# A change to a kernel

A Trainium2 kernel in raw Bass for eight cores. Each change is traced through the code before it is run; then its result is given, and at the end why.

## The inputs

From the reference program:

~~~python
kernel_name = 'mk_seq_postln_d1_jaxref_1024_541b17'
~~~

The reference program's inputs, by name, type and shape, before any split over the cores:

~~~text
L0_attn_x: float32 [8, 2048, 1024]
L0_attn_ln1_g: float32 [1024]
L0_attn_ln1_b: float32 [1024]
L0_attn_Wk: float32 [1024, 1024]
L0_attn_Wv: float32 [1024, 1024]
L0_attn_Wr: float32 [1024, 1024]
L0_attn_Wo: float32 [1024, 1024]
L0_attn_time_decay: float32 [1024]
L0_attn_time_first: float32 [1024]
L0_attn_mix_k: float32 [1024]
L0_attn_mix_v: float32 [1024]
L0_attn_mix_r: float32 [1024]
L0_attn_ln2_g: float32 [1024]
L0_attn_ln2_b: float32 [1024]
L0_attn_Wfk: float32 [1024, 4096]
L0_attn_Wfv: float32 [4096, 1024]
L0_attn_Wfr: float32 [1024, 1024]
L0_ffn_W_experts: float32 [8, 1024, 1024]
L0_ffn_b_experts: float32 [8, 1024]
L0_ffn_W_router: float32 [8, 1024]
L0_ffn_b_router: float32 [8]
~~~

## The kernel

This version passes the check below. Parts that the changes do not touch are left out, as marked.

~~~python
import numpy as np
import concourse.bass as bass
import concourse.mybir as mybir
from concourse.bass_utils import run_bass_kernel_spmd
F32 = mybir.dt.float32
BF16 = mybir.dt.bfloat16
I32 = mybir.dt.int32
U32 = mybir.dt.uint32
ALU = mybir.AluOpType
ACT = mybir.ActivationFunctionType
AX = mybir.AxisListType
D = 1024
NT = 8
L = 2048
C = 512
NC = L // C
NG = L // 128
F = 4096
E = 8
LNEPS = 1e-5
WKVEPS = 1e-8
ACT_SET_LN_EXP = 6
PAD = 60000.0
NR = 9
REG = 2048
HT = 22
NTILE = 2 * HT
XGR = 6
XTR = 3
RGR = 6
YOR = 4
NW = 5 * NC
def build_nc():
    nc = bass.Bass("TRN2", target_bir_lowering=False)
    def din(name, shape):
        return nc.dram_tensor(name, shape, F32, kind="ExternalInput").ap()
    def dint(name, shape, dt):
        return nc.dram_tensor(name, shape, dt, kind="Internal").ap()
# ... lines 39 to 50 left out
    brouter_h = din("b_router", [1, E])
    out_h = nc.dram_tensor("out", [L, D], F32, kind="ExternalOutput").ap()
# ... lines 53 to 62 left out
    MB = 17536
    CAP = 211808
    A0 = 12288
    cur = [0]
    def size_of(shape, dtype):
        return int(np.prod(shape[1:])) * (2 if dtype == BF16 else 4)
    def const_at(name, shape, dtype):
        off = cur[0]
        cur[0] = (off + size_of(shape, dtype) + 31) & ~31
        assert cur[0] <= A0, (name, cur[0])
        return nc.alloc_sbuf_tensor_at(name, shape, dtype, offset=MB + off)
    def at(name, shape, dtype, off):
        assert A0 + off + size_of(shape, dtype) <= CAP, (name, off)
        return nc.alloc_sbuf_tensor_at(name, shape, dtype, offset=MB + A0 + off)
# ... lines 77 to 82 left out
    iota_f = const_at("iota_f", [128, 128], F32)
    iota_p = const_at("iota_p", [128, 1], F32)
    ident_f = const_at("ident_f", [128, 128], F32)
    ident_b = const_at("ident_b", [128, 128], BF16)
    tri_b = const_at("tri_b", [128, 128], BF16)
    ones_b = const_at("ones_b", [128, 128], BF16)
    ones_f = const_at("ones_f", [1, 128], F32)
    wrt_sb = const_at("wrt_sb", [128, NT * E], F32)
    br_sb = const_at("br_sb", [1, E], F32)
    bexp_sb = const_at("bexp_sb", [E, D], BF16)
    carA = const_at("carA", [128, NT], F32)
    carB = const_at("carB", [128, NT], F32)
    st = [const_at(f"st{i}", [128, 12], F32) for i in range(2)]
    mv = [const_at(f"mv{i}", [128, 2], F32) for i in range(2)]
    ngm = [const_at(f"ngm{i}", [128, 1], F32) for i in range(2)]
# ... lines 98 to 102 left out
    lg = const_at("lg", [128, 8], F32)
# ... lines 104 to 115 left out
    t16 = const_at("t16", [128, 16], F32)
    rwsel = const_at("rwsel", [128, 2], F32)
    rank = const_at("rank", [128, 2], F32)
    ridx = const_at("ridx", [128, 2], F32)
    ridxu = [[const_at(f"ridxu{i}_{r}", [128, 1], U32) for r in range(2)] for i in range(2)]
    rowt = [[const_at(f"rowt{i}_{r}", [128, 4], F32) for r in range(2)] for i in range(2)]
    rwT_b = const_at("rwT_b", [E, 128], BF16)
    cnt = const_at("cnt", [128, 16], F32)
    cnti = const_at("cnti", [128, 16], I32)
    ntl = const_at("ntl", [128, 16], F32)
    inc_ = const_at("inc_", [128, 16], F32)
    ge16 = const_at("ge16", [128, 16], F32)
    gn16 = const_at("gn16", [128, 16], F32)
# ... lines 129 to 152 left out
    XP = C + 2
# ... lines 154 to 175 left out
    x3b = [at(f"x3b{i}", [128, D], BF16, 190496 + 2048 * i) for i in range(2)]
    x3T = at("x3T", [128, D], F32, 194592)
    Wxp = [at(f"Wxp{k}", [128, E * D], BF16, 16384 * k) for k in range(NT)]
    KORD = [4, 5, 6, 0, 1, 2, 3, 7]
    xg = [at(f"xg{i}", [128, D], BF16, 131104 + 2048 * i) for i in range(XGR)]
    xgT = [at(f"xgT{i}", [128, D], BF16, 143392 + 2048 * i) for i in range(XTR)]
    yo = [at(f"yo{i}", [128, D], F32, o) for i, o in enumerate((149536, 153632, 157728, 180256))]
    rg = [at(f"rg{i}", [128, D], F32, o) for i, o in enumerate((163872, 167968, 172064, 176160, 190496, 194592))]
    tabs = [at(f"tabs{r}", [HT, 512], F32, 180256 + 2048 * r) for r in range(2)]
    tabd = [at(f"tabd{r}", [HT, 3 * 128], F32, 184352 + 2048 * r) for r in range(2)]
    bank = [nc.alloc_psum_tensor(f"bank{i}", [128, 512], F32) for i in range(8)]
    Tb = [bank[i].bitcast(BF16) for i in range(2)]
    Tf = [bank[0], bank[1]]
    KB, VB, RB, WB = bank[2], bank[3], bank[4], [bank[6], bank[7]]
    KKB, RRB, FB = [bank[2], bank[3]], [bank[4], bank[5]], [bank[6], bank[7]]
    YB = [[bank[2 + 2 * i], bank[3 + 2 * i]] for i in range(3)]
    def sem(name):
        return nc.alloc_semaphore(name)
    col_ld, wrt_ld, br_ld, bexp_ld = sem("col_ld"), sem("wrt_ld"), sem("br_ld"), sem("bexp_ld")
    const, cdve, ewc, padset = sem("const"), sem("cdve"), sem("ewc"), sem("padset")
# ... lines 196 to 225 left out
    lgm, negs, exs = sem("lgm"), sem("negs"), sem("exs")
    rwds, rwtm, rwts, biasm, biase = (
        sem("rwds"), sem("rwtm"), sem("rwts"), sem("biasm"), sem("biase"))
# ... lines 229 to 238 left out
    def rows_of(h, g):
        return h[g * 128:(g + 1) * 128, :]
    def xtile(g):
        return xr[g - 2] if g in (2, 3) else xl[g % 2]
    def xtile_ld(g):
        return (xl_ld[g], 16) if g < 4 else (xl_ld[g % 2], 16 * (g // 2))
    def xnc(d, o, w):
        return xn[:, d * XP + o: d * XP + o + w]
    def ync(d, o, w):
        return yn[:, d * XP + o: d * XP + o + w]
    def blk(t, d):
        return t[:, d * C:(d + 1) * C]
    def wq(t, kt, o, w):
        return t[:, kt * D + o: kt * D + o + w]
    def halves(t, h):
        return t[:, h * C:(h + 1) * C]
    def u_ff(c, d):
        return 32 + d if c == 0 else 24 + 16 * c + d
    def u_rt(g, h):
        c, i = g // 4, g % 4
        return (48 + 16 * c if c < NC - 1 else 40 + 16 * c) + 2 * i + h
    def stages(c, idx):
        return [(s, 4 * c + i) for i in range(4) for s in (idx - 2 * i - 2,) if 0 <= s <= 4]
    def attn_t(c, d):
        lo = 2 if c == 0 else 0
        if c + 1 < NC and lo <= d < lo + 4:
            return [(c + 1, 2 * (d - lo)), (c + 1, 2 * (d - lo) + 1)]
        return []
    def attn_mix(c, d):
        if c + 1 == NC:
            return []
        if c == 0:
            return [[], [], [0], [1, 2], [3, 4], [5], [6], [7]][d]
        return [[0], [1], [2], [3], [4], [5], [6, 7], []][d]
# ... lines 273 to 276 left out
    def sq_src(h, off, w, n):
        return bass.AP(h.tensor, off, [[w, 128], [128 * w, NT], [1, n]])
    def sq_dst(t, o, n):
        return bass.AP(t, o, [[NT * D, 128], [D, NT], [1, n]])
    def load_xl(e, g):
        if g > 5:
            e.wait_ge(zs, g - 1)
        elif g > 3:
            e.wait_ge(zs, g - 3)
        e.dma_start(xtile(g)[:], rows_of(x_h, g)).then_inc(xtile_ld(g)[0], 16)
    def load_xr(e, g):
        if g > 1:
            e.wait_ge(wev, 2 * (g - 1))
        else:
            e.wait_ge(zs, 3 + g)
        e.dma_start(xr[g % 2][:], rows_of(x_h, g)).then_inc(xr_ld[g % 2], 16)
    def store_x2(e, g):
        e.wait_ge(wev, 2 * (g + 1))
        e.dma_start(rows_of(x2_hbm, g), xw[g % 2][:]).then_inc(x2_st[g % 2], 16)
    def store_z2(e, g):
        e.wait_ge(z2s, g + 1)
        e.dma_start(rows_of(z2_hbm, g), z2[g % 2][:]).then_inc(z2_st[g % 2], 16)
    def sync_prog(e):
        for g in range(4):
            load_xl(e, g)
        e.dma_start(cols[:], cols_h).then_inc(col_ld, 16)
        e.dma_start(wrt_sb[:], wrt_h).then_inc(wrt_ld, 16)
        e.dma_start(br_sb[:], brouter_h).then_inc(br_ld, 16)
        for g in range(4, 6):
            load_xl(e, g)
        e.wait_ge(padset, 2)
        for r in range(2):
            e.dma_start(bass.AP(tab_hbm[r].tensor, 0, [[NR * REG * 4 // 128, 128], [1, NR * REG * 4 // 128]]),
                        padt[:]).then_inc(tab_init[r], 16)
        for c in range(NC + 1):
            for d in range(NT):
# ... lines 313 to 322 left out
                if c == 4 and d == 0:
# ... lines 324 to 327 left out
                    e.dma_start(bass.AP(z2in, 0, [[4 * D, 128], [D, 4], [1, D]]),
                                bass.AP(z2_hbm.tensor, 0, [[D, 128], [128 * D, 4], [1, D]])).then_inc(z2in_ld, 16)
                    e.wait_ge(wfk_ca[1], 16)
                    e.dma_start(sq_dst(wring[1], 0, D), sq_src(wfk_b, D, F, D)).then_inc(ring_ld[1], 16)
# ... lines 332 to 362 left out
    def load_s(e, g):
        if g > 3:
            e.wait_ge(x3p_st[g % 4], 16 * (g // 4))
        e.wait_ge(x2_st[g % 2], 16 * (g // 2 + 1))
        e.dma_start(x3[g % 4][:], rows_of(x2_hbm, g)).then_inc(s_ld[g % 4], 16)
    def load_xh(e, g):
        for h in range(2):
            n = 2 * g + h
            if n > 1:
                e.wait_ge(xas, n - 1)
            e.dma_start(xh[h][:], x_h[g * 128:(g + 1) * 128, h * C:(h + 1) * C]).then_inc(xh_ld[h], 16)
    def store_x3b(e, g):
        e.wait_ge(x3c, g + 1)
        e.dma_start(rows_of(x3b_hbm, g), x3b[g % 2][:]).then_inc(x3b_st[g % 2], 16)
    def store_x3p(e, g):
        e.wait_ge(biase, 2 * (g + 1))
        e.dma_start(rows_of(x3p_hbm, g), x3[g % 4][:]).then_inc(x3p_st[g % 4], 16)
    def load_z2in(e, c):
        e.wait_ge(tp, u_ff(c - 1, 7) + 1)
        for i in range(2):
            e.wait_ge(z2_st[i], 16 * 2 * (c + 1))
        e.dma_start(bass.AP(z2in, 0, [[4 * D, 128], [D, 4], [1, D]]),
                    bass.AP(z2_hbm.tensor, c * C * D, [[D, 128], [128 * D, 4], [1, D]])).then_inc(z2in_ld, 16)
    def ff_sync(e):
        e.wait_ge(womm, 32)
# ... lines 388 to 392 left out
        for c in range(NC):
# ... lines 394 to 404 left out
            else:
                e.wait_ge(rrmm, 32)
                e.wait_ge(exp_ca, 16 * E)
                for k in (4, 5, 6):
                    load_plane(e, k, 0, E)
                load_plane(e, 7, 0, E // 2)
            for i in range(4):
                store_x3b(e, 4 * c + i)
                if i == 3:
                    store_x3p(e, 4 * c)
    def load_plane(e, k, lo, hi):
        e.dma_start(bass.AP(Wxp[k], lo * D, [[E * D, 128], [D, hi - lo], [1, D]]),
                    bass.AP(wexp_b.tensor, lo * D * D + k * 128 * D, [[D, 128], [D * D, hi - lo], [1, D]])
                    ).then_inc(wx_ld[k], 16)
    def moe_sync(e):
        e.wait_ge(ffe, 32)
        for k in range(3):
            load_plane(e, k, 0, E)
        for i in range(1, 4):
            store_x3p(e, 12 + i)
        load_plane(e, 3, 0, E)
        load_plane(e, 7, E // 2, E)
        for t in range(HT):
            e.wait_ge(yev, 2 * (t + 1))
            e.dma_start(y_hbm[t * 128:(t + 1) * 128, :], yo[t % YOR][:]).then_inc(y_st[t % YOR], 16)
        for i in range(YOR):
            e.wait_ge(o_st[i], 16 * sum(1 for t in range(HT, NTILE) if t % YOR == i))
    def pe_attn_t(e, c, d):
        n = 8 * c + d
        if d == 0:
            e.wait_ge(zs, 4 * (c + 1))
        if n > 1:
            e.wait_ge(te, n - 1)
        for i in range(4):
            m = e.transpose(Tb[n % 2][:, i * 128:(i + 1) * 128], z[i][:, d * 128:(d + 1) * 128], ident_b[:])
        m.then_inc(tp, 1)
    def pe_ff_t(e, c, d):
        n = u_ff(c, d)
        if d == 0:
            e.wait_ge(z2in_ld, 16 * (c + 1))
        e.wait_ge(te, n - 1)
        for i in range(4):
            m = e.transpose(Tb[n % 2][:, i * 128:(i + 1) * 128], z2in[:, i * D + d * 128: i * D + d * 128 + 128],
                            ident_b[:])
        m.then_inc(tp, 1)
    def pe_group(e, out, lhs, rhs, n, s, ready=None):
        for kt in range(n):
            if ready is not None:
                e.wait_ge(ready, kt + 1)
            m = e.matmul(out, lhs(kt), rhs(kt), start=(kt == 0), stop=(kt == n - 1))
        m.then_inc(s, 1)
    def pe_wo(e, c, d):
        n = 8 * c + d
        i, h = d // 2, d % 2
        if d == 0:
            e.wait_ge(ws, 8 * (c + 1))
            if c == 0:
                e.wait_ge(wo_ld, 16)
        if n > 1:
            e.wait_ge(wev, n - 1)
        pe_group(e, WB[h][:], lambda kt: wr_[c % 2][:, kt * C + i * 128: kt * C + i * 128 + 128],
                 lambda kt: wq(Wo_sb, kt, h * C, C), NT, womm)
# ... lines 467 to 500 left out
    def pe_stage(e, s, g):
        c = g // 4
        if s == 0:
            e.wait_ge(x3n, g + 1)
            for h in range(2):
                u = u_rt(g, h)
                e.wait_ge(te, u - 1)
                for j in range(4):
                    m = e.transpose(Tf[u % 2][:, j * 128:(j + 1) * 128],
                                    x3[g % 4][:, (4 * h + j) * 128:(4 * h + j + 1) * 128], ident_f[:])
                m.then_inc(tp, 1)
        elif s == 1:
            e.wait_ge(te, u_rt(g, 1) + 1)
            e.wait_ge(rre, 8 * (c + 1))
            if g == 0:
                e.wait_ge(wrt_ld, 16)
                e.wait_ge(br_ld, 16)
            else:
                e.wait_ge(rwts, g)
            for kt in range(NT):
                e.matmul(RRB[1][:, 0:8], x3T[:, kt * 128:(kt + 1) * 128], wrt_sb[:, kt * E:(kt + 1) * E],
                         start=(kt == 0), stop=False)
            e.matmul(RRB[1][:, 0:8], ones_f[0:1, :], br_sb[0:1, :], start=False, stop=True).then_inc(lgm, 1)
        elif s == 2:
            e.wait_ge(rwds, g + 1)
            e.matmul(RRB[1][:, 16:32], tri_b[:], oh[g % 2][:], start=True, stop=False)
            e.matmul(RRB[1][:, 16:32], ones_b[:], cum[:], start=False, stop=True)
            e.transpose(RRB[1][0:8, 128:256], rwd[:], ident_f[:]).then_inc(rwtm, 1)
        else:
            h = s - 3
            e.wait_ge(rwts, g + 1)
            e.wait_ge(rre, 8 * (c + 1))
            if g == 0 and h == 0:
                e.wait_ge(bexp_ld, 16)
            if 2 * g + h:
                e.wait_ge(biase, 2 * g + h)
            e.matmul(RRB[0][:, 0:C], rwT_b[0:E, :], bexp_sb[0:E, h * C:(h + 1) * C],
                     start=True, stop=True).then_inc(biasm, 1)
    def pe_ff(e):
        for c in range(NC):
            for j in range(32):
                q = j // 8
                n = 32 * c + j
                if j == 0:
                    e.wait_ge(yms, 8 * (c + 1))
                if j % 8 == 0:
                    w = 5 * c + q
                    e.wait_ge(ring_ld[w % 2], 16 * (w // 2 + 1))
                if n > 1:
                    e.wait_ge(relu, n - 1)
                elif n == 0:
                    e.wait_ge(eks, 32)
                else:
                    e.wait_ge(pvs, 32)
                slot = wring[(5 * c + q) % 2]
                pe_group(e, KKB[n % 2][:], lambda kt: wq(slot, kt, (j % 8) * 128, 128), lambda kt: blk(ym, kt), NT, kkmm)
                if c and j % 4 == 3:
                    for s, g in stages(c - 1, 8 + j // 4):
                        pe_stage(e, s, g)
            w = 5 * c + 4
            e.wait_ge(ring_ld[w % 2], 16 * (w // 2 + 1))
            if c == 0:
                e.wait_ge(qes, 32)
            else:
                e.wait_ge(biase, 8 * c)
                e.wait_ge(rwts, 4 * c)
            for k in range(8):
                n = 8 * c + k
                i, h = k // 2, k % 2
                if n > 1:
                    e.wait_ge(rre, n - 1)
                pe_group(e, RRB[h][:], lambda kt: ync(kt, 1 + i * 128, 128), lambda kt: wq(wring[w % 2], kt, h * C, C),
                         NT, rrmm)
            for k in range(8):
                n = 8 * c + k
                i, h = k // 2, k % 2
                if k == 0:
                    e.wait_ge(sq, 32 * (c + 1))
                    if c == 0:
                        for q in range(4):
                            e.wait_ge(wfv_ld[q], 16)
                        e.wait_ge(wev, 32)
                if n > 1:
                    e.wait_ge(ffe, n - 1)
                pe_group(e, FB[h][:], lambda j: kk[j][:, i * 128:(i + 1) * 128],
                         lambda j: wq(Wfv_q[j // 8], j % 8, h * C, C), 32, ffmm)
                if k == 0 and c + 1 < NC:
                    for d in range(NT):
                        pe_ff_t(e, c + 1, d)
                for s, g in stages(c, k):
                    pe_stage(e, s, g)
        for idx in range(8, 13):
            for s, g in stages(NC - 1, idx):
                pe_stage(e, s, g)
    def pe_index(e):
        e.wait_ge(rows, NG)
        e.matmul(RRB[1][:, 32:48], ones_b[:], cum[:], start=True, stop=True).then_inc(cntm, 1)
        e.wait_ge(blks, 1)
        for r in range(2):
            m = e.transpose(RRB[1][0:1, 256 + 128 * r: 384 + 128 * r], eoff[:, r:r + 1], ident_f[:])
        m.then_inc(eofm, 1)
        e.wait_ge(tabc, 1)
        e.wait_ge(ffe, 32)
        for r in range(2):
            for w in range(3):
                m = e.transpose(FB[0][:, (3 * r + w) * HT:(3 * r + w + 1) * HT], tabd[r][:, w * 128:(w + 1) * 128],
                                ident_f[0:HT, 0:HT])
        m.then_inc(tabm, 1)
    def pe_xt(e, t):
        e.wait_ge(xg_ld[t % XGR], 16 * (t // XGR + 1))
        if t > 1:
            e.wait_ge(xte, t - 1)
        for kt in range(NT):
            m = e.transpose(Tb[t % 2][:, kt * 128:(kt + 1) * 128], xg[t % XGR][:, kt * 128:(kt + 1) * 128], ident_b[:])
        m.then_inc(xtp, 1)
    def pe_moe(e):
        e.wait_ge(idxs, 2)
        e.wait_ge(eoffs, 1)
        e.wait_ge(relu, 32 * NC)
        e.wait_ge(te, u_rt(NG - 1, 1) + 1)
        pe_xt(e, 0)
        for t in range(NTILE):
# ... lines 623 to 628 left out
            with e.register() as slot_reg:
# ... lines 630 to 632 left out
                for i, kt in enumerate(KORD):
                    if t == 0:
                        e.wait_ge(wx_ld[kt], 32 if kt == 7 else 16)
                    for h in range(2):
                        m = e.matmul(YB[t % 3][h][:], xgT[t % XTR][:, kt * 128:(kt + 1) * 128],
# ... lines 638 to 645 left out
    def pe_prog(e):
        e.wait_ge(cdve, 1)
        pe_attention(e)
        e.wait_ge(cdve, 3)
        e.wait_ge(const, NCONST)
        pe_ff(e)
        pe_index(e)
        pe_moe(e)
    def act_ln_small(e, mvt, rst, ngt):
        e.activation(rst[:, 0:1], mvt[:, 1:2], ACT.Ln, bias=lneps[:, 0:1])
        e.drain()
        e.activation(rst[:, 0:1], rst[:, 0:1], ACT.Exp, scale=-0.5)
        e.drain()
        e.activation(rst[:, 1:2], ngt[:, 0:1], ACT.Identity, scale=rst[:, 0:1])
        e.drain()
    def act_z(e, g):
        e.wait_ge(bn1, g + 1)
        act_ln_small(e, mv[g % 2], rs[g % 2], ngm[g % 2])
        if g % 4 == 0 and g:
            e.wait_ge(tp, 8 * (g // 4))
        e.activation(z[g % 4][:], xtile(g)[:], ACT.Identity, scale=rs[g % 2][:, 0:1],
                     bias=rs[g % 2][:, 1:2]).then_inc(zs, 1)
    def act_evac(e, c, d):
        n = 8 * c + d
        e.wait_ge(tp, n + 1)
        if c:
            e.wait_ge(mix, 8 * (c - 1) + d + 1)
            e.copy(xnc(d, 0, 1), xnc(d, C, 1))
            e.drain()
        e.activation(xnc(d, 1, C), Tb[n % 2][:, 0:C], ACT.Identity, scale=g1[:, d:d + 1],
                     bias=b1[:, d:d + 1]).then_inc(te, 1)
    def act_ff_evac(e, c, d):
        n = u_ff(c, d)
        e.wait_ge(tp, n + 1)
        if c:
            if d == 0:
                e.wait_ge(yms, 8 * c)
                e.wait_ge(rrmm, 8 * c)
            e.copy(ync(d, 0, 1), ync(d, C, 1))
            e.drain()
        elif d == 0:
            e.wait_ge(ynz, 1)
        e.activation(ync(d, 1, C), Tb[n % 2][:, 0:C], ACT.Identity, scale=g2[:, d:d + 1],
                     bias=b2[:, d:d + 1]).then_inc(te, 1)
    def act_z2(e, g):
        e.wait_ge(bn2, g + 1)
        act_ln_small(e, mv2[g % 2], rs2[g % 2], ngm2[g % 2])
        if g > 1:
            e.wait_ge(z2_st[g % 2], 16 * (g // 2))
        e.activation(z2[g % 2][:], xw[g % 2][:], ACT.Identity, scale=rs2[g % 2][:, 0:1],
                     bias=rs2[g % 2][:, 1:2]).then_inc(z2s, 1)
    def act_ek(e, n):
        e.wait_ge(kmm, n + 1)
        if n > 1:
            e.wait_ge(scb, n - 1)
        e.activation(ek[n % 2][:], KB[:], ACT.Exp).then_inc(eks, 1)
    def act_lnb(e, n):
        e.wait_ge(scb, n + 1)
        e.copy(carB[:, n % NT: n % NT + 1], Bs[n % 2][:, C - 1:C]).then_inc(carb, 1)
        e.drain()
        e.activation(Bs[n % 2][:], Bs[n % 2][:], ACT.Ln, bias=wkveps[:, 0:1]).then_inc(lnb, 1)
    def act_q(e, n):
        e.wait_ge(rmm, n + 1)
        if n > 1:
            e.wait_ge(ws, n - 1)
        e.activation(qs[n % 2][:], RB[:], ACT.Exp, scale=-1.0).then_inc(qes, 1)
        e.drain()
        e.activation(qs[n % 2][:], qs[n % 2][:], ACT.Ln, bias=1.0).then_inc(l1s, 1)
    def act_rc(e, n):
        e.wait_ge(lsum, n + 1)
        e.activation(qs[n % 2][:], qs[n % 2][:], ACT.Exp, scale=-1.0).then_inc(rcs, 1)
# ... lines 717 to 742 left out
    def act_stage(e, s, g):
        if s == 0:
            if g:
                e.wait_ge(lgm, g)
            for h in range(2):
                u = u_rt(g, h)
                e.wait_ge(tp, u + 1)
                e.copy(x3T[:, h * C:(h + 1) * C], Tf[u % 2][:]).then_inc(te, 1)
        elif s == 1:
            e.wait_ge(negs, g + 1)
            e.activation(ex8[:], mx8[:], ACT.Exp, bias=negm[:, 0:1]).then_inc(exs, 1)
    def act_ln3(e, g):
        e.wait_ge(bn3, g + 1)
        act_ln_small(e, mv2[g % 2], rs2[g % 2], ngm2[g % 2])
        e.activation(x3[g % 4][:], x3[g % 4][:], ACT.Identity, scale=rs2[g % 2][:, 0:1],
                     bias=rs2[g % 2][:, 1:2]).then_inc(x3n, 1)
    def act_ff(e):
        for c in range(NC):
# ... lines 761 to 769 left out
            for s in range(8 + 2):
                e.drain()
                if s < 8:
# ... lines 773 to 775 left out
                    e.wait_ge(rrmm, n + 1)
                    e.activation(rrt[s % 3][:], RRB[s % 2][:], ACT.Exp, scale=-1.0).then_inc(rre, 1)
                if 1 <= s < 9:
                    e.activation(rrt[(s - 1) % 3][:], rrt[(s - 1) % 3][:], ACT.Ln, bias=1.0)
                if s >= 2:
                    k = s - 2
                    e.activation(halves(rr[k // 2], k % 2), rrt[k % 3][:], ACT.Exp, scale=-1.0).then_inc(rrs, 1)
            for k in range(8):
                if k == 0 and c + 1 < NC:
                    for d in range(NT):
                        act_ff_evac(e, c + 1, d)
                if k % 2 == 1:
                    act_ln3(e, 4 * c + k // 2)
                for s, g in stages(c, k):
                    act_stage(e, s, g)
        for idx in range(8, 13):
            for s, g in stages(NC - 1, idx):
                act_stage(e, s, g)
    def act_moe(e):
        def evac(t):
            e.wait_ge(xtp, t + 1)
            if t >= XTR:
                e.wait_ge(pmm, t - XTR + 1)
            e.copy(xgT[t % XTR][:], Tb[t % 2][:]).then_inc(xte, 1)
        evac(0)
        for t in range(NTILE):
            if t + 1 < NTILE:
                evac(t + 1)
            if t > HT:
                act_fin(e, t - 1)
        act_fin(e, NTILE - 1)
    def act_fin(e, t):
        k = t - HT
        e.wait_ge(bn4, k + 1)
        act_ln_small(e, mv[k % 2], rs[k % 2], ngm[k % 2])
        e.activation(yo[t % YOR][:], yo[t % YOR][:], ACT.Identity, scale=rs[k % 2][:, 0:1],
                     bias=rs[k % 2][:, 1:2]).then_inc(lno, 1)
    def act_prog(e):
        e.add_instruction(mybir.InstLoadActFuncSet(
            name=e.bass.get_next_instruction_name(), act_func_set_id=ACT_SET_LN_EXP, ins=[], outs=[]))
        e.wait_ge(const, 3)
        for g in range(4):
            act_z(e, g)
        e.wait_ge(const, NCONST)
        e.wait_ge(col_ld, 16)
        e.activation(tdtmp[:], td, ACT.Exp)
# ... lines 822 to 827 left out
    def dve_stats(e, src, stt, mvt, ngt, s):
        e.bn_stats(stt[:, 0:6], src[:, 0:C])
        e.bn_stats(stt[:, 6:12], src[:, C:D])
        e.drain()
        e.bn_aggr(mvt[:], stt[:])
        e.drain()
        e.tensor_scalar(ngt[:], mvt[:, 0:1], -1.0, None, ALU.mult).then_inc(s, 1)
    def dve_ln1(e, g):
        s, v = xtile_ld(g)
        e.wait_ge(s, v)
        if g > 1:
            e.wait_ge(zs, g - 1)
        dve_stats(e, xtile(g), st[g % 2], mv[g % 2], ngm[g % 2], bn1)
    def mix_one(e, dst, m, c, d, s):
        e.scalar_tensor_tensor(blk(dst[c % 2], d), blk(xm_r[c % 2], d), m[:, d:d + 1], xnc(d, 0, C),
                               ALU.mult, ALU.add).then_inc(s, 1)
    def dve_dx(e, c, d):
        e.wait_ge(te, 8 * c + d + 1)
        if c > 1 and d == 0:
            e.wait_ge(rmm, 8 * (c - 1))
        e.tensor_tensor(blk(xm_r[c % 2], d), xnc(d, 1, C), xnc(d, 0, C), ALU.subtract)
        e.drain()
    def dve_mix(e, c, d):
        dve_dx(e, c, d)
        mix_one(e, xm_k, mk, c, d, mixk)
        mix_one(e, xm_v, mvv, c, d, mixv)
        mix_one(e, xm_r, mr, c, d, mix)
    def dve_scan(e, n):
# ... lines 856 to 868 left out
        else:
            ia, ib = carA[:, d:d + 1], carB[:, d:d + 1]
            e.wait_ge(carb, 8 * (c - 1) + d + 1)
        e.tensor_tensor_scan(Bs[n % 2][:], ew_b, ek[n % 2][:], ib, ALU.mult, ALU.add).then_inc(scb, 1)
        e.tensor_tensor_scan(As[n % 2][:], ew_b, pp[n % 2][:], ia, ALU.mult, ALU.add)
    def dve_lsum(e, n):
        e.wait_ge(lnb, n + 1)
        e.wait_ge(l1s, n + 1)
        e.tensor_tensor(qs[n % 2][:], qs[n % 2][:], Bs[n % 2][:], ALU.add).then_inc(lsum, 1)
    def dve_w(e, n):
        c, d = n // NT, n % NT
        e.wait_ge(rcs, n + 1)
        if c > 1 and d == 0:
            e.wait_ge(womm, 8 * (c - 1))
        if n == 0:
            for r in range(2):
                e.wait_ge(tab_init[r], 16)
        e.tensor_copy(carA[:, d:d + 1], As[n % 2][:, C - 1:C])
        e.tensor_tensor(blk(wr_[c % 2], d), As[n % 2][:], qs[n % 2][:], ALU.mult).then_inc(ws, 1)
    def dve_resid(e, c, d):
# ... lines 889 to 891 left out
        if h == 0:
            e.wait_ge(xr_ld[g % 2], 16 * (g // 2 + 1))
            if g > 1:
                e.wait_ge(z2s, g - 1)
                e.wait_ge(x2_st[g % 2], 16 * (g // 2))
        e.tensor_tensor(halves(xw[g % 2], h), WB[h][:], halves(xr[g % 2], h), ALU.add).then_inc(wev, 1)
        e.drain()
        e.bn_stats(st2[g % 2][:, 6 * h:6 * h + 6], halves(xw[g % 2], h))
# ... lines 900 to 904 left out
    def dve_ym(e, c, d):
        n = u_ff(c, d)
        e.wait_ge(te, n + 1)
        if c and d == 0:
            e.wait_ge(kkmm, 32 * c)
        e.tensor_tensor(blk(ym, d), ync(d, 1, C), ync(d, 0, C), ALU.add).then_inc(yms, 1)
    def dve_attention(e):
        for d in range(NT):
# ... lines 913 to 934 left out
        for d in range(NT):
            dve_resid(e, NC - 1, d)
            dve_ym(e, 0, d)
    def dve_stage(e, s, g):
        if s == 1:
            e.wait_ge(lgm, g + 1)
            e.tensor_copy(lg[:], RRB[1][:, 0:8])
            e.drain()
            e.max(mx8[:], lg[:])
            e.drain()
            e.tensor_scalar(negm[:], mx8[:, 0:1], -1.0, None, ALU.mult).then_inc(negs, 1)
            e.max_index(ix8[:], mx8[:], lg[:])
            e.drain()
            e.tensor_copy(ixf[:], ix8[:, 0:2])
# ... lines 949 to 965 left out
            e.drain()
            e.scalar_tensor_tensor(rwd[:], o12[:, 0:8], pw[:, 0:1], rwd[:], ALU.mult, ALU.add).then_inc(rwds, 1)
        elif s == 2:
            e.wait_ge(rwtm, g + 1)
# ... lines 970 to 984 left out
                e.tensor_scalar(rowt[g % 2][r][:, 0:1], iota_p[:], float(g * 128), None, ALU.add)
                e.tensor_copy(rowt[g % 2][r][:, 2:3], ridx[:, 0:1])
            e.drain()
            for r in range(2):
                i = e.tensor_copy(rowt[g % 2][r][:, 1:2], rwsel[:, r:r + 1])
            i.then_inc(rows, 1)
            if g:
                e.wait_ge(biasm, 2 * g)
            e.tensor_copy(rwT_b[:], RRB[1][0:8, 128:256]).then_inc(rwts, 1)
        elif s >= 3:
            h = s - 3
            e.wait_ge(biasm, 2 * g + h + 1)
            e.wait_ge(x3c, g + 1)
            e.tensor_tensor(halves(x3[g % 4], h), RRB[0][:, 0:C], halves(x3[g % 4], h), ALU.add).then_inc(biase, 1)
    def dve_ff(e):
        for c in range(NC):
            for j in range(32):
                e.wait_ge(relu, 32 * c + j + 1)
                e.tensor_tensor(kk[j][:], kk[j][:], kk[j][:], ALU.mult).then_inc(sq, 1)
                if c and j % 4 == 3:
                    for s, g in stages(c - 1, 8 + j // 4):
                        dve_stage(e, s, g)
            for k in range(8):
                n = 8 * c + k
                g, h = 4 * c + k // 2, k % 2
                if k == 0:
                    e.wait_ge(rrs, 8 * (c + 1))
                e.wait_ge(ffmm, n + 1)
                if n > 1:
                    e.wait_ge(x3a, n - 1)
                e.tensor_tensor(t1[n % 2][:], FB[h][:], halves(rr[k // 2], h), ALU.mult).then_inc(ffe, 1)
                e.wait_ge(x3a, n + 1)
                e.bn_stats(st2[g % 2][:, 6 * h:6 * h + 6], halves(x3[g % 4], h))
                if h == 1:
                    if g > 1:
                        e.wait_ge(x3n, g - 1)
                    e.drain()
                    e.bn_aggr(mv2[g % 2][:], st2[g % 2][:])
                    e.drain()
                    e.tensor_scalar(ngm2[g % 2][:], mv2[g % 2][:, 0:1], -1.0, None, ALU.mult).then_inc(bn3, 1)
                if c + 1 < NC and k in (1, 2):
                    for d in range(4 * (k - 1), 4 * k):
                        dve_ym(e, c + 1, d)
                for s, g in stages(c, k):
                    dve_stage(e, s, g)
        for idx in range(8, 13):
            for s, g in stages(NC - 1, idx):
                dve_stage(e, s, g)
    def dve_index(e):
        def role(t, r):
            return t[:, 8 * r:8 * r + 8]
        e.wait_ge(cntm, 1)
        e.tensor_scalar(cnt[:], RRB[1][:, 32:48], 127.0, None, ALU.add)
        e.drain()
        e.tensor_copy(cnti[:], cnt[:])
        e.drain()
        e.tensor_single_scalar(cnti[:], cnti[:], 7, ALU.arith_shift_right)
        e.drain()
        e.tensor_copy(ntl[:], cnti[:])
        e.drain()
        for r in range(2):
            e.tensor_tensor_scan(role(inc_, r), ones8[:], role(ntl, r), 0.0, ALU.mult, ALU.add)
        e.drain()
        e.tensor_scalar(ge16[:], inc_[:], iota_p[:, 0:1], None, ALU.is_le)
        e.drain()
        e.tensor_tensor(gn16[:], ge16[:], ntl[:], ALU.mult)
        e.tensor_reduce(et[:], bass.AP(ge16, 0, [[16, 128], [8, 2], [1, 8]]), AX.X, ALU.add)
        e.drain()
        e.tensor_reduce(it[:], bass.AP(gn16, 0, [[16, 128], [8, 2], [1, 8]]), AX.X, ALU.add)
        e.tensor_scalar(eoff[:], et[:], 7.0, None, ALU.min)
        e.drain()
        e.tensor_scalar(it[:], it[:], iota_p[:, 0:1], -1.0, ALU.subtract, ALU.mult)
        e.drain()
        e.tensor_scalar(it[:], it[:], 15.0, None, ALU.min)
        e.drain()
        e.scalar_tensor_tensor(blk_f[:], et[:], 16.0, it[:], ALU.mult, ALU.add)
        e.tensor_scalar(eoff[:], eoff[:], float(D), None, ALU.mult)
        e.drain()
        for r in range(2):
            i = e.tensor_copy(blk_u[r][:], blk_f[:, r:r + 1])
        i.then_inc(blks, 1)
        e.tensor_scalar(dlt[:], ntl[:, 0:8], 128.0, -float(REG), ALU.mult, ALU.add)
        e.wait_ge(eofm, 1)
        e.tensor_copy(eoff_i[:], RRB[1][0:1, 256:512]).then_inc(eoffs, 1)
        for r in range(2):
            e.wait_ge(tab_ld, 32)
            i = e.tensor_copy(bass.AP(tabd[r], 0, [[384, HT], [128, 3], [1, 128]]),
                              bass.AP(tabs[r], 0, [[512, HT], [1, 3], [4, 128]]))
        i.then_inc(tabc, 1)
        e.wait_ge(tabm, 1)
        for r in range(2):
            e.tensor_copy(tok_u[r][:], FB[0][:, 66 * r: 66 * r + HT])
            i = e.tensor_copy(rwc[r][:], FB[0][:, 66 * r + HT: 66 * r + 2 * HT])
        i.then_inc(idxs, 1)
        e.tensor_copy(code[:], FB[0][:, 66 + 2 * HT: 66 + 3 * HT])
        e.drain()
        e.tensor_copy(yid[:], code[:])
        for x in range(1, E):
            e.drain()
            e.tensor_scalar(ytmp[:], code[:], float(REG * x), dlt[:, x - 1:x], ALU.is_ge, ALU.mult)
            e.drain()
            e.tensor_tensor(yid[:], yid[:], ytmp[:], ALU.add)
        e.drain()
        e.tensor_copy(yid_u[:], yid[:]).then_inc(idxs, 1)
    def dve_moe(e):
        for t in range(NTILE):
            r, k = (0, t) if t < HT else (1, t - HT)
            for h in range(2):
                if h == 0:
                    e.wait_ge(pmm, t + 1)
                    e.wait_ge(rg_ld[t % RGR], 16 * (t // RGR + 1))
                    if t >= YOR:
                        p = t - YOR
                        if p < HT:
                            e.wait_ge(y_st[t % YOR], 16 * (p // YOR + 1))
                        else:
                            e.wait_ge(o_st[t % YOR], 16 * sum(1 for q in range(HT, p + 1) if q % YOR == t % YOR))
                e.scalar_tensor_tensor(halves(yo[t % YOR], h), YB[t % 3][h][:], rwc[r][:, k:k + 1],
                                       halves(rg[t % RGR], h), ALU.mult, ALU.add).then_inc(yev, 1)
            if r:
                if k > 1:
                    e.wait_ge(lno, k - 1)
                e.drain()
                dve_stats(e, yo[t % YOR], st[k % 2], mv[k % 2], ngm[k % 2], bn4)
    def dve_prog(e):
        e.wait_ge(const, 2)
        e.tensor_scalar(ident_b[:], iota_f[:], iota_p[:, 0:1], None, ALU.is_equal).then_inc(cdve, 1)
        for g in range(4):
            dve_ln1(e, g)
        e.tensor_scalar(ident_f[:], iota_f[:], iota_p[:, 0:1], None, ALU.is_equal).then_inc(cdve, 1)
        e.tensor_scalar(tri_b[:], iota_f[:], iota_p[:, 0:1], None, ALU.is_gt).then_inc(cdve, 1)
        e.wait_ge(const, NCONST)
        e.wait_ge(col_ld, 16)
        dve_attention(e)
        dve_ff(e)
        dve_index(e)
        dve_moe(e)
    NCONST = 13
    def cast_load(e, dst, src, s):
        e.dma_start(dst, src).then_inc(s, 16)
    def pool_casts(e, k):
        if k < 4:
            cast_load(e, bass.AP(wfk_b.tensor, k * D, [[F, D], [1, D]]), bass.AP(Wfk_h.tensor, k * D, [[F, D], [1, D]]),
                      wfk_ca[k])
        elif k == 4:
            cast_load(e, wfr_b, Wfr_h, wfr_ca)
        elif k < 9:
            q = k - 5
            cast_load(e, wfv_b[q * D:(q + 1) * D, :], Wfv_h[q * D:(q + 1) * D, :], wfv_ca[q])
        else:
            ex = k - 9
            cast_load(e, wexp_b[ex], WexpT_h[ex], exp_ca)
    def pool_attention(e):
        for k in range(9):
            e.wait_ge(kmm, 3 * k + 4)
            pool_casts(e, k)
        e.wait_ge(tp, 32)
        e.wait_ge(zs, 16)
        e.wait_ge(mix, 32)
        e.memset(bass.AP(yn, 0, [[NT * XP, 128], [XP, NT], [1, 1]]), 0.0).then_inc(ynz, 1)
    def pool_xadd(e, g):
        e.wait_ge(s_ld[g % 4], 16 * (g // 4 + 1))
        for h in range(2):
            e.wait_ge(xh_ld[h], 16 * (g + 1))
            e.tensor_tensor(halves(x3[g % 4], h), xh[h][:], halves(x3[g % 4], h), ALU.add).then_inc(xas, 1)
    def pool_stage(e, s, g):
        if s == 2:
            e.wait_ge(rows, g + 1)
            for r in range(2):
                e.indirect_dma_start(tab_hbm[r], bass.IndirectOffsetOnAxis(ridxu[g % 2][r][:], 0),
                                     rowt[g % 2][r][:], None).then_inc(sc_st[g % 2][r], 16)
    def pool_ff(e):
        for c in range(NC):
            if c:
                for m in range(5):
                    for s, g in stages(c - 1, 8 + m):
                        pool_stage(e, s, g)
            for i in range(4):
                pool_xadd(e, 4 * c + i)
            if c == 0:
                e.wait_ge(kkmm, 24)
            for k in ((9, 10), (11, 12, 13), (14, 15, 16), ())[c]:
                pool_casts(e, k)
            for k in range(8):
                n = 8 * c + k
                g, h = 4 * c + k // 2, k % 2
                e.wait_ge(ffe, n + 1)
                e.tensor_tensor(halves(x3[g % 4], h), t1[n % 2][:], halves(x3[g % 4], h), ALU.add).then_inc(x3a, 1)
                if h == 1:
                    e.wait_ge(x3n, g + 1)
                    if g > 1:
                        e.wait_ge(x3b_st[g % 2], 16 * (g // 2))
                    e.tensor_copy(x3b[g % 2][:], x3[g % 4][:]).then_inc(x3c, 1)
                for s, g in stages(c, k):
                    pool_stage(e, s, g)
        for idx in range(8, 13):
            for s, g in stages(NC - 1, idx):
                pool_stage(e, s, g)
    def pool_moe(e):
        last_row = e.to_reg(L - 1)
        last_y = e.to_reg(HT * 128 - 1)
        e.wait_ge(blks, 1)
        for i in range(2):
            for r in range(2):
                e.wait_ge(sc_st[i][r], 16 * 8)
        for i in range(2):
            e.wait_ge(x3b_st[i], 16 * 8)
        for r in range(2):
            src = bass.AP(tab_hbm[r].tensor, 0, [[512, NR * 16], [1, 512]])
            e.indirect_dma_start(tabs[r][:], None, src, bass.IndirectOffsetOnAxis(blk_u[r][0:HT, :], 0)
                                 ).then_inc(tab_ld, 16)
        e.wait_ge(idxs, 1)
        def gather_x(t):
            r, k = (0, t) if t < HT else (1, t - HT)
            if t >= XGR:
                e.wait_ge(xtp, t - XGR + 1)
            e.indirect_dma_start(xg[t % XGR][:], None, x3b_hbm, bass.IndirectOffsetOnAxis(tok_u[r][:, k:k + 1], 0),
                                 bounds_check=last_row, oob_is_err=False).then_inc(xg_ld[t % XGR], 16)
        def gather_r(t):
            r, k = (0, t) if t < HT else (1, t - HT)
            if t >= RGR:
                e.wait_ge(yev, 2 * (t - RGR + 1))
            if t == 0:
                for i in range(4):
                    e.wait_ge(x3p_st[i], 16 * 4)
            if t == HT:
                e.wait_ge(idxs, 2)
                for i in range(YOR):
                    e.wait_ge(y_st[i], 16 * sum(1 for q in range(HT) if q % YOR == i))
            if r == 0:
                e.indirect_dma_start(rg[t % RGR][:], None, x3p_hbm, bass.IndirectOffsetOnAxis(tok_u[0][:, k:k + 1], 0),
                                     bounds_check=last_row, oob_is_err=False).then_inc(rg_ld[t % RGR], 16)
            else:
                e.indirect_dma_start(rg[t % RGR][:], None, y_hbm, bass.IndirectOffsetOnAxis(yid_u[:, k:k + 1], 0),
                                     bounds_check=last_y, oob_is_err=False).then_inc(rg_ld[t % RGR], 16)
        def scatter(t):
            k = t - HT
            e.wait_ge(lno, k + 1)
            e.indirect_dma_start(out_h, bass.IndirectOffsetOnAxis(tok_u[1][:, k:k + 1], 0), yo[t % YOR][:], None,
                                 bounds_check=last_row, oob_is_err=False).then_inc(o_st[t % YOR], 16)
        for t in range(5):
            gather_x(t)
            if t > 1:
                gather_r(t - 2)
        for t in range(NTILE):
            if t + 3 == HT:
                for k in range(t + 5, t + 9):
                    gather_x(k)
            elif t + 5 < NTILE and not HT - 3 < t <= HT:
                gather_x(t + 5)
            if t + 3 < NTILE:
                gather_r(t + 3)
            if t - 3 >= HT:
                scatter(t - 3)
        for t in range(NTILE - 3, NTILE):
            scatter(t)
    def pool_prog(e):
        e.iota(iota_f[:], [[1, 128]], channel_multiplier=0, allow_small_or_imprecise_dtypes=True).then_inc(const, 1)
        e.iota(iota_p[:], [[1, 1]], channel_multiplier=1, allow_small_or_imprecise_dtypes=True).then_inc(const, 1)
        e.memset(lneps[:], LNEPS).then_inc(const, 1)
        for h in range(2):
            for dst, src, s in [(Wk_sb, Wk_h, wk_ld), (Wv_sb, Wv_h, wv_ld), (Wr_sb, Wr_h, wr_ld)]:
                cast_load(e, sq_dst(dst, h * C, C), sq_src(src, h * C, D, C), s[h])
        cast_load(e, sq_dst(Wo_sb, 0, D), sq_src(Wo_h, 0, D, D), wo_ld)
        cast_load(e, bexp_sb[:], bexp_h, bexp_ld)
        e.memset(wkveps[:], WKVEPS).then_inc(const, 1)
        e.memset(ones_b[:], 1.0).then_inc(const, 1)
        e.memset(ones_f[:], 1.0).then_inc(const, 1)
        e.memset(ones8[:], 1.0).then_inc(const, 1)
        e.memset(cum[:], 0.0).then_inc(const, 1)
        e.memset(bass.AP(xn, 0, [[NT * XP, 128], [XP, NT], [1, 1]]), 0.0).then_inc(const, 1)
        for i in range(2):
            for r in range(2):
                e.memset(rowt[i][r][:], 0.0).then_inc(const, 1)
        e.memset(padt[:], 0.0).then_inc(padset, 1)
        e.wait_ge(padset, 1)
        e.memset(bass.AP(padt, 0, [[NR * REG * 4 // 128, 128], [4, NR * REG // 128]]), PAD).then_inc(padset, 1)
        pool_attention(e)
        pool_ff(e)
# ... lines 1264 to 1266 left out
        def _(eng):
            sync_prog(eng)
        @blkk.gpsimd
        def _(eng):
            pool_prog(eng)
        @blkk.tensor
        def _(eng):
            pe_prog(eng)
        @blkk.vector
        def _(eng):
            dve_prog(eng)
        @blkk.scalar
        def _(eng):
            act_prog(eng)
# ... lines 1281 to 1284 left out
    def col(name):
        return np.asarray(inputs[name]).reshape(NT, 128).T
# ... lines 1287 to 1314 left out
~~~

## The check

Each version is built for the chip and then run in the instruction-level simulator with its race detector on. The run must end, and the outputs must be finite and agree with the reference within bounds. A version can fail by a data race, a semaphore race, a deadlock, NaN or inf, wrong values, a read of memory that it has not written, or a refusal by the build. The simulator fills memory that was never written with NaN and refuses most reads of bytes that still belong to an earlier tile. The race detector takes semaphore waits and drains, with what follows from them, as order. Queue order serves between TensorE's matmuls and transposes, except in the row-tile case below; on another engine it does not order a compute instruction's write after an earlier compute instruction's read, whatever the distance. It also counts as data races, when nothing orders them, two engines on one PSUM bank and 32-partition quadrant, reads included; two matmuls from different row tiles of one tiling mode into one bank and quadrant; and two Pool instructions in which different Q7 cores both read or both write the same 16 partitions, the cores being counted from each operand's start partition. A wait on an engine's compute instruction covers its earlier compute instructions. Most reads of SBUF or PSUM bytes last written under another tensor's name are refused, padding included.

## Change 1, to the kernel above

~~~diff
--- before.py
+++ after.py
@@ -28,7 +28,7 @@
 XGR = 6
 XTR = 3
 RGR = 6
-YOR = 4
+YOR = 5
 NW = 5 * NC
 def build_nc():
     nc = bass.Bass("TRN2", target_bir_lowering=False)
@@ -86,9 +86,8 @@
     ident_b = const_at("ident_b", [128, 128], BF16)
     tri_b = const_at("tri_b", [128, 128], BF16)
     ones_b = const_at("ones_b", [128, 128], BF16)
-    ones_f = const_at("ones_f", [1, 128], F32)
     wrt_sb = const_at("wrt_sb", [128, NT * E], F32)
-    br_sb = const_at("br_sb", [1, E], F32)
+    br_sb = const_at("br_sb", [128, E], F32)
     bexp_sb = const_at("bexp_sb", [E, D], BF16)
     carA = const_at("carA", [128, NT], F32)
     carB = const_at("carB", [128, NT], F32)
@@ -179,7 +178,7 @@
     KORD = [4, 5, 6, 0, 1, 2, 3, 7]
     xg = [at(f"xg{i}", [128, D], BF16, 131104 + 2048 * i) for i in range(XGR)]
     xgT = [at(f"xgT{i}", [128, D], BF16, 143392 + 2048 * i) for i in range(XTR)]
-    yo = [at(f"yo{i}", [128, D], F32, o) for i, o in enumerate((149536, 153632, 157728, 180256))]
+    yo = [at(f"yo{i}", [128, D], F32, o) for i, o in enumerate((149536, 153632, 157728, 180256, 184352))]
     rg = [at(f"rg{i}", [128, D], F32, o) for i, o in enumerate((163872, 167968, 172064, 176160, 190496, 194592))]
     tabs = [at(f"tabs{r}", [HT, 512], F32, 180256 + 2048 * r) for r in range(2)]
     tabd = [at(f"tabd{r}", [HT, 3 * 128], F32, 184352 + 2048 * r) for r in range(2)]
@@ -253,12 +252,21 @@
     def halves(t, h):
         return t[:, h * C:(h + 1) * C]
     def u_ff(c, d):
-        return 32 + d if c == 0 else 24 + 16 * c + d
+        if c == 0:
+            return 32 + d
+        return 24 + 16 * c + (d if d < 6 else d + 2)
     def u_rt(g, h):
         c, i = g // 4, g % 4
-        return (48 + 16 * c if c < NC - 1 else 40 + 16 * c) + 2 * i + h
+        if c == NC - 1:
+            return 40 + 16 * c + 2 * i + h
+        return 40 + 16 * c + (6 if i == 0 else 8 + 2 * i) + h
     def stages(c, idx):
-        return [(s, 4 * c + i) for i in range(4) for s in (idx - 2 * i - 2,) if 0 <= s <= 4]
+        out = []
+        for i in range(3, -1, -1):
+            pos = idx - 2 * i - 2
+            if 0 <= pos <= 5 and pos != 3:
+                out.append((pos if pos < 3 else pos - 1, 4 * c + i))
+        return out
     def attn_t(c, d):
         lo = 2 if c == 0 else 0
         if c + 1 < NC and lo <= d < lo + 4:
@@ -301,7 +309,7 @@
             load_xl(e, g)
         e.dma_start(cols[:], cols_h).then_inc(col_ld, 16)
         e.dma_start(wrt_sb[:], wrt_h).then_inc(wrt_ld, 16)
-        e.dma_start(br_sb[:], brouter_h).then_inc(br_ld, 16)
+        e.dma_start(br_sb[:], bass.AP(brouter_h.tensor, 0, [[0, 128], [1, E]])).then_inc(br_ld, 16)
         for g in range(4, 6):
             load_xl(e, g)
         e.wait_ge(padset, 2)
@@ -408,20 +416,24 @@
                 for k in (4, 5, 6):
                     load_plane(e, k, 0, E)
                 load_plane(e, 7, 0, E // 2)
-            for i in range(4):
+            for i in range(4 if c + 1 < NC else 3):
                 store_x3b(e, 4 * c + i)
-                if i == 3:
-                    store_x3p(e, 4 * c)
+            if c + 1 < NC:
+                store_x3p(e, 4 * c)
     def load_plane(e, k, lo, hi):
         e.dma_start(bass.AP(Wxp[k], lo * D, [[E * D, 128], [D, hi - lo], [1, D]]),
                     bass.AP(wexp_b.tensor, lo * D * D + k * 128 * D, [[D, 128], [D * D, hi - lo], [1, D]])
                     ).then_inc(wx_ld[k], 16)
     def moe_sync(e):
+        store_x3p(e, 12)
         e.wait_ge(ffe, 32)
-        for k in range(3):
+        for k in range(2):
             load_plane(e, k, 0, E)
-        for i in range(1, 4):
-            store_x3p(e, 12 + i)
+        store_x3b(e, 15)
+        store_x3p(e, 13)
+        load_plane(e, 2, 0, E)
+        store_x3p(e, 14)
+        store_x3p(e, 15)
         load_plane(e, 3, 0, E)
         load_plane(e, 7, E // 2, E)
         for t in range(HT):
@@ -514,13 +526,12 @@
             e.wait_ge(rre, 8 * (c + 1))
             if g == 0:
                 e.wait_ge(wrt_ld, 16)
-                e.wait_ge(br_ld, 16)
             else:
                 e.wait_ge(rwts, g)
             for kt in range(NT):
-                e.matmul(RRB[1][:, 0:8], x3T[:, kt * 128:(kt + 1) * 128], wrt_sb[:, kt * E:(kt + 1) * E],
-                         start=(kt == 0), stop=False)
-            e.matmul(RRB[1][:, 0:8], ones_f[0:1, :], br_sb[0:1, :], start=False, stop=True).then_inc(lgm, 1)
+                m = e.matmul(RRB[1][:, 0:8], x3T[:, kt * 128:(kt + 1) * 128], wrt_sb[:, kt * E:(kt + 1) * E],
+                             start=(kt == 0), stop=(kt == NT - 1))
+            m.then_inc(lgm, 1)
         elif s == 2:
             e.wait_ge(rwds, g + 1)
             e.matmul(RRB[1][:, 16:32], tri_b[:], oh[g % 2][:], start=True, stop=False)
@@ -584,12 +595,12 @@
                     e.wait_ge(ffe, n - 1)
                 pe_group(e, FB[h][:], lambda j: kk[j][:, i * 128:(i + 1) * 128],
                          lambda j: wq(Wfv_q[j // 8], j % 8, h * C, C), 32, ffmm)
-                if k == 0 and c + 1 < NC:
-                    for d in range(NT):
+                if k < 4 and c + 1 < NC:
+                    for d in range(2 * k, 2 * k + 2):
                         pe_ff_t(e, c + 1, d)
                 for s, g in stages(c, k):
                     pe_stage(e, s, g)
-        for idx in range(8, 13):
+        for idx in range(8, 14):
             for s, g in stages(NC - 1, idx):
                 pe_stage(e, s, g)
     def pe_index(e):
@@ -781,14 +792,14 @@
                     k = s - 2
                     e.activation(halves(rr[k // 2], k % 2), rrt[k % 3][:], ACT.Exp, scale=-1.0).then_inc(rrs, 1)
             for k in range(8):
-                if k == 0 and c + 1 < NC:
-                    for d in range(NT):
+                if k < 4 and c + 1 < NC:
+                    for d in range(2 * k, 2 * k + 2):
                         act_ff_evac(e, c + 1, d)
                 if k % 2 == 1:
                     act_ln3(e, 4 * c + k // 2)
                 for s, g in stages(c, k):
                     act_stage(e, s, g)
-        for idx in range(8, 13):
+        for idx in range(8, 14):
             for s, g in stages(NC - 1, idx):
                 act_stage(e, s, g)
     def act_moe(e):
@@ -801,9 +812,10 @@
         for t in range(NTILE):
             if t + 1 < NTILE:
                 evac(t + 1)
-            if t > HT:
-                act_fin(e, t - 1)
-        act_fin(e, NTILE - 1)
+            if t > HT + 1:
+                act_fin(e, t - 2)
+        for t in range(NTILE - 2, NTILE):
+            act_fin(e, t)
     def act_fin(e, t):
         k = t - HT
         e.wait_ge(bn4, k + 1)
@@ -938,7 +950,9 @@
     def dve_stage(e, s, g):
         if s == 1:
             e.wait_ge(lgm, g + 1)
-            e.tensor_copy(lg[:], RRB[1][:, 0:8])
+            if g == 0:
+                e.wait_ge(br_ld, 16)
+            e.tensor_tensor(lg[:], RRB[1][:, 0:8], br_sb[:], ALU.add)
             e.drain()
             e.max(mx8[:], lg[:])
             e.drain()
@@ -1022,12 +1036,12 @@
                     e.bn_aggr(mv2[g % 2][:], st2[g % 2][:])
                     e.drain()
                     e.tensor_scalar(ngm2[g % 2][:], mv2[g % 2][:, 0:1], -1.0, None, ALU.mult).then_inc(bn3, 1)
-                if c + 1 < NC and k in (1, 2):
-                    for d in range(4 * (k - 1), 4 * k):
+                if c + 1 < NC and k < 4:
+                    for d in range(2 * k, 2 * k + 2):
                         dve_ym(e, c + 1, d)
                 for s, g in stages(c, k):
                     dve_stage(e, s, g)
-        for idx in range(8, 13):
+        for idx in range(8, 14):
             for s, g in stages(NC - 1, idx):
                 dve_stage(e, s, g)
     def dve_index(e):
@@ -1156,7 +1170,7 @@
     def pool_ff(e):
         for c in range(NC):
             if c:
-                for m in range(5):
+                for m in range(6):
                     for s, g in stages(c - 1, 8 + m):
                         pool_stage(e, s, g)
             for i in range(4):
@@ -1177,7 +1191,7 @@
                     e.tensor_copy(x3b[g % 2][:], x3[g % 4][:]).then_inc(x3c, 1)
                 for s, g in stages(c, k):
                     pool_stage(e, s, g)
-        for idx in range(8, 13):
+        for idx in range(8, 14):
             for s, g in stages(NC - 1, idx):
                 pool_stage(e, s, g)
     def pool_moe(e):
@@ -1249,7 +1263,6 @@
         cast_load(e, bexp_sb[:], bexp_h, bexp_ld)
         e.memset(wkveps[:], WKVEPS).then_inc(const, 1)
         e.memset(ones_b[:], 1.0).then_inc(const, 1)
-        e.memset(ones_f[:], 1.0).then_inc(const, 1)
         e.memset(ones8[:], 1.0).then_inc(const, 1)
         e.memset(cum[:], 0.0).then_inc(const, 1)
         e.memset(bass.AP(xn, 0, [[NT * XP, 128], [XP, NT], [1, 1]]), 0.0).then_inc(const, 1)
~~~

### Trace

1. Hunks in order.
- `YOR` 4→5; a fifth `yo` at offset 184352; semaphores `y_st`, `o_st` are indexed modulo 5.
- `ones_f` removed; `br_sb` becomes `[128, E]`, loaded by a zero-step DRAM source; the router bias moves from a PE matmul to a DVE `tensor_tensor`, and the `br_ld` wait moves with it.
- `u_ff`, `u_rt` renumber the transposes in banks 0 and 1 (`tp`, `te`).
- `stages` skips position 3, runs to position 5, and lists `i` from 3 down to 0; the tail loops go to 14 and the Pool loop to `range(6)`.
- Sync moves `store_x3b(15)`, the `store_x3p` calls and some `load_plane` calls.
- `pe_ff_t`, `act_ff_evac`, `dve_ym` spread over k = 0..3, two per step.
- `act_fin` lags by two tiles.
- The memset of `ones_f`, with its `.then_inc(const, 1)`, is removed.

2. Space and the new `yo`. `br_sb` still takes 32 bytes per partition and `ones_f` gives back 512, so the constants shrink. `yo[4]` covers 184352 to 188448, below the `rg` at 190496. It overlaps both `tabd` tiles, 184352 and 186400. Is `tabd` still being read when t = 4 writes? `tabm` follows the PE transposes of `tabd`; DVE waits `tabm` in `dve_index` before `dve_moe`. That wait orders the overwrite.

3. Router bias operands. `e.tensor_tensor(lg[:], RRB[1][:, 0:8], br_sb[:], ALU.add)` has one PSUM input and one SBUF input, and the Trainium skill's PSUM page allows VectorE at most one tensor input from PSUM. `br_sb` is written by the broadcast DMA on all 128 partitions under its own name, and DVE waits `br_ld` at 16 for g = 0. The DMA page permits a source that repeats. PE has no remaining reader of `ones_f` among the printed lines.

4. Transpose numbering. For c = 0: `u_ff(1, d)` gives 40..45 for d = 0..5 and 48, 49 for d = 6, 7; `u_rt(0, h)` gives 46, 47; g = 1, 2, 3 give 50..55. PE at k = 0, 1, 2 issues d = 0..5; `stages(0, 2)` then issues 46, 47; k = 3 issues 48, 49; k = 4 issues 50, 51. For the last chunk, `u_ff(3, ·)` is 72..77, 80, 81, then group 2 ends at 87 and group 3 starts at 88. ACT runs in the same order, so the numbering is consistent.

5. The `const` count. Is every increment that `NCONST` counts still there? Pool increments in order: `iota_f` 1, `iota_p` 2, `lneps` 3, `wkveps` 4, `ones_b` 5, formerly `ones_f` 6, `ones8`, `cum`, `xn` to 9, and four `rowt` memsets to 13. That is exactly `NCONST = 13`. Without `ones_f` the sequence ends at 12. The diff leaves `NCONST = 13` as it is: the hunks on both sides of that line carry the same offset of 14 lines, so nothing changes there. `padt` increments `padset`, not `const`.

6. Who waits. ACT runs `e.wait_ge(const, 3)`, does four `act_z`, then `e.wait_ge(const, NCONST)`: value 12, wait for 13. DVE passes `const` 2, does four `dve_ln1`, gives `cdve` 3, then waits on the same 13. PE waits on it before `pe_ff`. Could a left-out line supply the thirteenth? The printed increments already made 13 before the change, and `pool_prog` is printed whole up to `pool_ff`. The left-out parts of `act_prog` lie beyond its wait; no printed line elsewhere increments `const`. So ACT stops before `activation(tdtmp[:], td, ACT.Exp)` and DVE before `dve_attention`. Pool then stalls at the latest in `pool_attention`, whose `kmm` and `mix` waits need the attention phase: the DVE that makes `mixk` has stopped. All engines end in waits.

7. Does anything fail earlier? Up to that point only the startup runs: the iotas, memsets, cast loads, the first x loads, `dve_ln1`, four `act_z`. The altered startup access is the `br_sb` load, whose only reader is far later. Removing the memset drops no other ordering, because later Pool memsets write different tiles. Nothing there races or reads unwritten bytes.

8. The new `stages` order, apart from the count. At idx 6, `stages(0, 6)` lists i = 2 pos 0 (s 0, g 2), i = 1 pos 2 (s 2, g 1), i = 0 pos 4 (s 3, g 0). DVE in s 2, g 1 runs `if g: e.wait_ge(biasm, 2 * g)`, a wait for 2. The second `biasm` comes from PE s 4, g 0, at idx 7, after `e.wait_ge(biase, 2 * g + h)` = 1. The first `biase` comes from DVE s 3, g 0, which sits behind s 2, g 1 in the DVE queue. DVE waits on PE and PE on DVE: a second cycle. The old list put i = 0 first, with s 4, g 0 ahead of s 2, g 1 at idx 6, so both of g 0's bias halves were issued before that wait.

9. Remaining places. `store_x3p(12)` waits `biase` 26, before `load_plane` calls that need `ffe` 32; both come later than the stall. `act_fin` at lag two issues tiles 22..43 in full: t = 24 gives 22, t = 43 gives 41, then 42 and 43. The `o_st` totals in `moe_sync` use `YOR` generically; the allocation of `y_st` and `o_st` is left out, so nothing is claimed about it.

10. Weighing. The `const` shortfall is certain on every schedule and is met at startup; the `stages` cycle would stop the run later by itself. Both are hangs. The forecast is that ACT and DVE wait for a thirteenth increment that never comes, and the run deadlocks.

Verdict before the run: it deadlocks (chance of passing: 2 in 100).

### Result

The version deadlocked.

~~~text
DeadlockException: Deadlock detected!
simulate(): machine quiescent with 5 timeline(s) still parked — deadlock:
  Core 0: DVE is stuck at I-8904 (EventSemaphore, just before kernel.py:860): const (Sem104) is 12 and must be >= 13. Everything found on this core that adds to it has run; PL I-725 (Memset, kernel.py:1271) is the last in program order.
  Core 0: ACT is stuck at I-11807 (EventSemaphore, just before kernel.py:833): const (Sem104) is 12 and must be >= 13. Everything found on this core that adds to it has run; PL I-725 (Memset, kernel.py:1271) is the last in program order.
  Core 0: SP is stuck at I-268 (EventSemaphore, just before kernel.py:294): zs (Sem138) is 4 and must be >= 5. ACT I-11839 (Activation, kernel.py:677) would add 1, but comes 32 instructions after I-11807, where ACT is stuck; 11 more instructions would add to it.
  Core 0: PL is stuck at I-729 (EventSemaphore, just before kernel.py:1138): kmm (Sem145) is 0 and must be >= 4. PE I-1322 (Matmult, kernel.py:466) would add 1, but comes 46 instructions after I-1276, where PE is stuck; 31 more instructions would add to it.
  Core 0: PE is stuck at I-1276 (EventSemaphore, just before kernel.py:451): te (Sem140) is 0 and must be >= 1. ACT I-11814 (Activation, kernel.py:686) would add 1, but comes 7 instructions after I-11807, where ACT is stuck; 95 more instructions would add to it.
~~~

## Trying a fix

Steps 5 and 6 found this fault: ACT and DVE read const 12 against NCONST 13, and the last increment has run. NCONST must become 12. Step 8 found the cycle hidden behind it, between biasm 2 and biase 1; oldest group first in `stages` cures that.

~~~diff
--- before.py
+++ after.py
@@ -263,5 +263,5 @@
     def stages(c, idx):
         out = []
-        for i in range(3, -1, -1):
+        for i in range(4):
             pos = idx - 2 * i - 2
             if 0 <= pos <= 5 and pos != 3:
@@ -1134,5 +1134,5 @@
         dve_index(e)
         dve_moe(e)
-    NCONST = 13
+    NCONST = 12
     def cast_load(e, dst, src, s):
         e.dma_start(dst, src).then_inc(s, 16)
~~~

Twelve increments now meet every NCONST wait. At idx 6 DVE gives biase 1 before s 2 of g 1; at idx 7 PE issues s 4 of g 0, giving biasm 2, before s 1 of g 2 waits for rwts 2. Later groups repeat this, also across chunks. Each idx holds at most one s 0, so the tp and te numbers stand. The risk lies in left-out waits and the first users of the bytes under yo[4]. Chance of passing: 85 in 100.

The patched version passed the check.

The passing run, made in the simulator and not on a chip, confirms that twelve increments suffice and that both edits together finish. It proves neither edit alone: the count fault was met, the `stages` cycle never. The patch cures the count. For the cycle it gives up the change's newest-group-first order and keeps the skipped position and the spread transposes. No other printed `const` threshold needs mending.

## Why change 1 failed

The rule for the first fault comes from the code: a wait threshold must not exceed the increments issued. Before the change the `ones_f` memset supplied the thirteenth.

The rule for the second, which no run reached, is that the increment a wait needs must not be queued behind that wait, nor depend on another engine's wait for an increment that is queued behind it. Here `biasm` 2 comes from PE, whose own wait needs `biase` 1, and that increment is behind the DVE wait. Before the change, `stages` listed the oldest group first.

A chip would hang too, because no instruction makes the missing count. The Trainium skill's page on debugging hangs lists unsatisfiable semaphore waits as a cause.

The trace in hindsight. Step 5 decided it, and step 6 named the two waits and the engines they stop; the message confirms both.

Step 4 has false words: "group 2 ends at 87 and group 3 starts at 88". By `u_rt`, group 2 uses 52 and 53, while 86 and 87 belong to group 11 and 88 to group 12. The conclusion that the numbering is consistent is unaffected.

Step 7's list of what runs before the stall is incomplete. PE stops in `pe_attn_t` at n = 2, so its first two sets of transposes had been issued, and SP stops past the table fill. The change alters neither.

Step 8 calls its finding "a second cycle", but the first fault is not a cycle: it is a missing count. The cycle stands on the printed code, but no run met it: the first stopped at startup, and the patched version already had the other order. The allocation of `y_st` and `o_st`, about which step 9 claims nothing, is settled: the patched version leaves it alone, uses index 4 and passes.

To carry over. When a change removes an initialising instruction that increments a shared counting semaphore, recount every increment against each constant threshold waited for. When it reorders pipeline stages, follow each wait to the increment it needs, through the waits of the other engines, and check that the chain never comes to an increment queued behind that same wait.
